# A change to a kernel

A Trainium2 kernel in raw Bass. Each change is traced through the code before it is run; then its result is given, and at the end why.

## The inputs

From the reference program:

~~~python
kernel_name = 'mk_xattn_ffn_d2_seqx_r8_12bbb5'
~~~

The reference program's inputs, by name, type and shape:

~~~text
x: float32 [4, 512, 128]
ctx_1024: float32 [4, 32, 128]
L0_xattn_ln_m_g: float32 [128]
L0_xattn_ln_m_b: float32 [128]
L0_xattn_ln_l_g: float32 [128]
L0_xattn_ln_l_b: float32 [128]
L0_xattn_Wq: float32 [128, 1024]
L0_xattn_Wkv: float32 [128, 2048]
L0_xattn_Wout: float32 [1024, 128]
L0_ffn_router_w: float32 [128, 8]
L0_ffn_router_b: float32 [8]
L0_ffn_w1: float32 [8, 128, 1024]
L0_ffn_w2: float32 [8, 512, 128]
L1_xattn_w_q: float32 [128, 128]
L1_xattn_w_kv: float32 [128, 16]
L1_xattn_w_concat: float32 [128, 128]
L1_ffn_Wr: float32 [128, 8]
L1_ffn_Wg: float32 [8, 128, 256]
L1_ffn_Wu: float32 [8, 128, 256]
L1_ffn_Wd: float32 [8, 256, 128]
~~~

## The kernel

This version passes the check below. Parts that the changes do not touch are left out, as marked.

~~~python
from contextlib import ExitStack
import concourse.bass as bass
from concourse import mybir
F32 = mybir.dt.float32
F32R = mybir.dt.float32r
I32 = mybir.dt.int32
U32 = mybir.dt.uint32
ALU = mybir.AluOpType
ACT = mybir.ActivationFunctionType
AX = mybir.AxisListType
P = 128
BANK = 512
EPS = 1e-5
class Steps:
    def __init__(self, sem, names):
        self.sem, self.names = sem, names
    def at(self, run, name):
        return self.sem, run * len(self.names) + self.names.index(name) + 1
def rounds(background, order, steps, lanes):
    for _ in range(steps):
        for job in background[:lanes]:
            try:
                name = next(job)
            except StopIteration:
                background.remove(job)
                continue
            if name is not None:
                order.append(name)
def build(nc, x, ctx, lnm_g, lnm_b, lnl_g, lnl_b, Wq, Wkv, Wout, rw, rb, w1, w2, cq, ckv, cc, Wr, Wg, Wu, Wd, out):
    B, S, D = x.shape
    M = ctx.shape[1]
    INNER = Wq.shape[1]
    DH = 64
    H = INNER // DH
    E = rw.shape[1]
    F_B = w2.shape[1]
    F_D = Wd.shape[1]
    HC = 16
    DC = D // HC
    TPB = S // P
    NT = B * TPB
    KT = S // P
    TOPS_OF = TPB + 1
    PAIRS = H // 2
    N = B * S
    ROW = D + 2
    TILES_B = (N - E) // P + E
    TILES_D = (2 * N - E) // P + E
    KNOWN = [(B - 1, B), (2, 3, B)]
    FIRST = [(0, *(-(-((w + 1) * k * S - E * (P - 1)) // P) - w for k in KNOWN[w][:-1])) for w in range(2)]
    EARLY = [FIRST[0][1], FIRST[1][1]]
    BEGUN = 2
    LAG = (1, 2)
    GROUP = 4
    RING = 12
    OTS = GROUP + 2
    ALL = B * PAIRS
    assert D == P and B * M == P and S == BANK and HC * M == BANK
    with ExitStack() as stack:
        def sb(name, *shape, dt=F32):
            return stack.enter_context(nc.sbuf_tensor(name, [P, *shape], dt))
        def sem(name):
            return stack.enter_context(nc.semaphore(name))
        X = sb("X", NT, D)
        NRM = sb("NRM", TPB, ROW)
        WC = sb("WC", 4, D)
        WKREP = WC[:, 3, :]
        CTX, CTXN, CT = (WC[:, i, :] for i in range(3))
        STATS = sb("STATS", B, TPB, 6)
        MV = sb("MV", B, TPB, 2)
        RSTD = sb("RSTD", B, TPB)
        NMR = sb("NMR", B, TPB)
        MINUS_HALF = sb("MINUS_HALF", TPB)
        IDENT = sb("IDENT", P)
        ONES = sb("ONES", P)
        GAINS = sb("GAINS", 4)
        GROWS = WC[0:4, 3, :]
        XT = sb("XT", S)
        CTH = sb("CTH", P, dt=F32R)
        CTL = sb("CTL", P, dt=F32R)
        CTRAW = sb("CTRAW", P)
        WOUT = sb("WOUT", PAIRS, D)
        KCH = sb("KCH", PAIRS, P, dt=F32R)
        KCF = sb("KCF", PAIRS, P)
        TOPS = sb("TOPS", TPB, 2, 2)
        TOPT = sb("TOPT", P + 16 * TPB)
        MINUS = sb("MINUS", P, dt=F32R)
        with ExitStack() as queries:
            QF = queries.enter_context(nc.sbuf_tensor("QF", [P, GROUP, S], F32))
            TOPROW = queries.enter_context(nc.sbuf_tensor("TOPROW", [P, GROUP, S], F32R))
        BIG = sb("BIG", 3, KT * INNER)
        V = BIG[:, 1:3, :].rearrange("p k (t n) -> p k t n", t=KT)
        VC = sb("VC", B, PAIRS // GROUP, P)
        PT = sb("PT", 4, KT, S)
        PTT = PT[:, :, :, :].rearrange("p a k n -> p (a k n)").rearrange("p (r t h n) -> p r t h n", r=2, t=KT, h=2)
        PTC = sb("PTC", 2, 2, S)
        WA = PT[:, 0:2, :, :].rearrange("p a k n -> p (a k n)")[:, 0:3 * INNER]
        PSUMS = sb("PSUMS", 2, 2, S)
        ROWS_F = sb("ROWS_F", GROUP + 1, 32)
        REC = sb("REC", S)
        RECS = sb("RECS", S, dt=F32R)
        SPREAD_F = PT[:, 2, 0, :].rearrange("p (a n) -> p a n", a=GROUP)
        MINUS_F = PT[:, 2, 1, 0:P]
        SPREAD = sb("SPREAD", GROUP, P, dt=F32R)
        OT = sb("OT", OTS, S)
        RW = sb("RW", 2, E)
        RB = sb("RB", E)
        RBT = RB[:, :].unsqueeze(1).broadcast_to([P, TPB, E])
        TIE = sb("TIE", TPB, E)
        ROUT = sb("ROUT", 2, 6, TPB, E)
        RSM = sb("RSM", 2, 8, TPB)
        PLACE = sb("PLACE", 2, 3, TPB, E)
        SLOT = sb("SLOT", 2, 2, TPB, dt=I32)
        RUN = sb("RUN", 2, NT + 1, E)
        LOWER = sb("LOWER", P)
        TOKEN = sb("TOKEN", 2 * NT)
        EMPTY = sb("EMPTY", ROW)
        LIST_ROWS = [E * N + TILES_B * P, E * N + TILES_D * P]
        NUMBERS = [sb(f"NUMBERS_{w}", LIST_ROWS[i] // P, dt=I32)[:, :] for i, w in enumerate("bd")]
        LIN = sb("LIN", E * NT)
        INCL = sb("INCL", E, E)
        TAB = sb("TAB", 4, E)
        ROW_OF = sb("ROW_OF", TILES_D, dt=I32)
        DONE = sb("DONE", E)
        NEXT = sb("NEXT", E)
        LINB = sb("LINB", TILES_D)
        W_OF = sb("W_OF", TILES_D, dt=I32)
        KREP = PT[:, 1, 0, 0:P]
        VREP = sb("VREP", B, DC)
        with ExitStack() as first:
            def sb1(name, *shape):
                return first.enter_context(nc.sbuf_tensor(name, [P, *shape], F32R))
            WH = sb1("WH", 3, INNER)
            WL = sb1("WL", 3, INNER)
            XTH = sb1("XTH", 2, S)
            XTL = sb1("XTL", 2, S)
            QH = sb1("QH", 2, S)
            QL = sb1("QL", 2, S)
            KH = sb1("KH", 2, S)
            KL = sb1("KL", 2, S)
        W2ALL = sb("W2ALL", E * F_B)
        SIL = sb("SIL", 3, BANK)
        XGT = sb("XGT", 3, P)
        XG = sb("XG", RING, ROW)
        PASSED = sb("PASSED", TILES_D, E)
        SHIFT = sb("SHIFT", TILES_D, E)
        HAS = sb("HAS", E, NT)
        TAB8 = sb("TAB8", E, E)
        LINROW = sb("LINROW", 2, TILES_D)
        WS = sb("WS", 4, BANK)
        YS = sb("YS", 8, P)
        CMASK = sb("CMASK", HC)
        CMASK4 = sb("CMASK4", 4)
        CTREP = PT[:, 0, 2, :].rearrange("p (b c k) -> p b c k", b=B, c=4)
        C_BUFS = PTC[:, :, :, :].rearrange("p a b n -> p (a b n)")
        KBD = C_BUFS[:, 0:B * P].rearrange("p (b h k) -> p b h k", b=B, h=4)
        TOPC = C_BUFS[:, BANK:2 * BANK].rearrange("p (t c n) -> p t c n", t=TPB, c=4)
        TOPROWC = C_BUFS[:, 2 * BANK:3 * BANK]
        MINUSC = C_BUFS[:, 3 * BANK:3 * BANK + P]
        VBD = C_BUFS[:, 3 * BANK + P:3 * BANK + P + B * 32].rearrange("p (b n) -> p b n", b=B)
        SUMBD = C_BUFS[:, 3 * BANK + P + B * 32:3 * BANK + P + (B + 1) * 32]
        PSUM = stack.enter_context(nc.psum_tensor("PSUM", [P, 8, BANK], F32))
        W1G, W1U = BIG[:, 0, :], BIG[:, 1, :]
        WGUALL = BIG[:, 0, :]
        WDALL = BIG[:, 1, 0:E * 2 * F_D]
        INTS = [PSUMS[:, 0, i, 0:E * NT].bitcast(I32) for i in range(2)]
        TOKEN_INTS = PSUMS[:, 0, 0, E * NT:E * NT + NT].bitcast(I32)
        NORMS = [BIG[:, 2, i * TPB * ROW:(i + 1) * TPB * ROW] for i in range(2 * B - 1)]
        NORM = [NORMS[b].rearrange("p (t n) -> p t n", t=TPB) for b in range(B)]
        NORM2 = [NORMS[B + b].rearrange("p (t n) -> p t n", t=TPB) for b in range(B - 1)] + [NRM[:, :, :]]
        FEAT = [OT[:, b, :] for b in range(B)]
        QT = [NORMS[b][:, 0:S] for b in range(B)]
        OC = PSUMS[:, :, 0, :]
        def dram(name, rows, width):
            return nc.dram_tensor(name, [rows, width], F32, kind="Internal").ap()
        LIST = [dram("lists_b", E * N + TILES_B * P, ROW), dram("lists_d", E * N + TILES_D * P, ROW)]
        RES = [dram("results_b", N + LIST_ROWS[0], D), dram("results_d", 2 * N + LIST_ROWS[1], D)]
# ... lines 178 to 190 left out
        CONST = Steps(sem("consts"), ["ident0", "ident", "half", "ones", "empty", "numbers", "topt", "minus0", "rows0", "spread0",
# ... lines 192 to 199 left out
        RUN_OF = {name: i for i, name in enumerate(runs)}
        LN = Steps(sem("ln"), ["stats", "aggr"])
        LNP = Steps(sem("ln_pool"), ["eps", "less", "rstd", "bias"])
        s_nrm = sem("normed")
        LNB = [Steps(sem(f"ln_{b}"), ["stats", "aggr"]) for b in range(B)]
        LNBP = [Steps(sem(f"ln_pool_{b}"), ["eps", "less", "rstd", "bias"]) for b in range(B)]
# ... lines 206 to 210 left out
        TURN_OF = {name: i + 1 for i, name in enumerate(turns)}
        s_tr = sem("lane_turned")
        CTD = Steps(sem("ctx_dve"), ["ct", "low", "raw"])
        s_cth = sem("ctx_high")
        XTD = Steps(sem("features_dve"), ["feat", "low"])
# ... lines 216 to 242 left out
        TABLES = Steps(sem("tables"), ["has", "used", "mul", "shift", "incl", "incl2", "passed", "moved", "row", "row_of",
                                       "exp", "w_of"])
        EARLY_TABLES = Steps(sem("early_tables"), ["has", "used", "mul", "shift", "incl", "incl2", "passed", "moved", "row",
                                                   "row_of", "exp", "w_of", "done", "next", "base"])
        MID_TABLES = Steps(sem("mid_tables"), EARLY_TABLES.names)
        s_tx, s_xt = sem("list_turned"), sem("list_kept")
        s_ws = sem("expert_weights_kept")
        s_gu, s_sil, s_hid = sem("gate_up"), sem("silu"), sem("hidden")
        s_dn, s_ysc = sem("down"), sem("scaled")
        CMASKS = Steps(sem("masks"), ["one", "from", "head", "topc", "minus0", "minus1", "minus2", "minus3", "minus4"])
        CD = Steps(sem("kv_dve"), ["wk", "ctrep", "krep", "vrep", "mask4"])
        CP = Steps(sem("kv_pe"), ["k", "v"])
        s_kb, s_vb = sem("kb"), sem("vb")
        s_taken = [sem("taken_b"), sem("taken_d")]
        CPP = [Steps(sem(f"c_pe{b}"), ["turn", "q", "top", "topturn", "scores", "sums", "pv", "made"]) for b in range(B)]
        CPA = [Steps(sem(f"c_act{b}"), ["feat", "q", "toprow", "exp0", "exp1"]) for b in range(B)]
        CPD = [Steps(sem(f"c_dve{b}"), ["top0", "top1", "rec", "normed"]) for b in range(B)]
        s_cadd = sem("c_added")
        TAKES_BANKS = {"values", "context_values", "qk", "top", "max_turn", "scores", "context_scores", "context_sums", "spread", "out", "a_turn", "r0_turn", "r0_logits", "r0_run"}
        ITERATION = (
# ... lines 263 to 265 left out
        def put(i, at, name, a):
            beside[i].setdefault(at, []).append((name, a))
# ... lines 268 to 309 left out
        for i in range(ALL):
            for at in ITERATION:
                if at[0] == "s":
                    order.append(("scores", (i, int(at[1]))))
                elif at in ("qk", "mt") and i + 1 < ALL:
                    order.append(("qk" if at == "qk" else "max_turn", i + 1))
                elif at[0] == "t" and i + 1 < ALL:
                    order.append(("top", (i + 1, int(at[1]))))
                elif at[0] == "p":
                    order += [("pv", (i - 1, int(at[1])))] if i else instead[int(at[1])]
                elif at == "rows" and i and i % 2 == 0:
                    order.append(("rows", i - 1))
                else:
# ... lines 323 to 329 left out
        rest += [("one_over", (last, c)) for c in range(1, 4)] + [("context_sums", (last, 1), 4, 2), ("context_add", (last, 1)),
                 ("e_tables", 2), ("masks", 0)]
        rest += [("kv", 0), ("kv_kept", 0), ("spread", GROUP * last, 0, 2), ("spread", GROUP * last + 2, 4, 2), ("ex", 0), ("ex", 1),
                 ("ek", 0), ("ek", 1), ("e_tables", 3), ("out", last, 0, 1), ("add", last), ("ew", 0), ("ew", 1), ("eg", 0), ("r0_stats", b),
                 ("r0_rstd", b), ("kv_spread", 0), ("es", 0), ("ew", 2), ("ex", 2), ("ek", 2), ("eg", 1), ("ed", 0), ("eg", 2), ("r0_out", b),
                 ("r0_turn", b, 4, 1), ("es", 1), ("r0_logits", b, 5, 1), ("r0_top", b), ("ew", 3), ("ed", 1), ("ex", 3), ("r0_hot", b),
                 ("ek", 3), ("r0_run", b, 4, 1), ("r0_slot", b), ("r0_send", b), ("table", 0), ("eg", 3), ("es", 2), ("ew", 4),
                 ("table", 1), ("ev", 0), ("ed", 2), ("table", 2), ("es", 3), ("ex", 4), ("ek", 4), ("table", 3),
                 ("ev", 1), ("eg", 4), ("table", 4), ("ev", 2), ("table", 5), ("es", 4), ("ed", 3),
                 ("ev", 3), ("ed", 4), ("ev", 4)]
        order_a, place, out_at, sums_at = [], 0, {}, {}
# ... lines 341 to 347 left out
        for name, a, *banks in rest:
            order_a.append((name, a, *(banks or (0, 0))))
            if name == "out":
                out_at[a] = order_a[-1][2]
            if name == "context_sums":
                sums_at[a] = order_a[-1][2]
        scored = [(name, a) for name, a, place, banks in order_a if name in ("scores", "context_scores")]
        SCORED = {step: i + 1 for i, step in enumerate(scored)}
        def scores_of(i):
            return SCORED["scores", (i, KT - 1)]
        def context_of(g):
            return SCORED["context_scores", g]
        order_c = [(step.rstrip("01234"), int(step[-1])) for step in (
            "c_stats0 c_scale0 c_norm0 c_stats1 c_scale1 c_feat0 c_stats2 c_scale2 c_norm1 c_q0 c_feat1 c_stats3 "
            "c_norm2 c_top0 c_q1 c_topturn0 c_scores0 c_feat2 c_top1 c_scale3 c_norm3 c_pv0 c_topturn1 c_scores1 "
            "c_feat3 c_proj0 r_stats0 r_scale0 c_pv1 c_q2 r_norm0 c_q3 c_top2 r_turn0 r_logits0 c_topturn2 r_hot0 "
            "r_rest0 c_proj1 r_stats1 c_scores2 r_scale1 r_norm1 r_run0 r_slot0 r_front0 c_top3 r_back0 c_pv2 r_turn1 "
            "c_topturn3 r_logits1 c_scores3 r_hot1 r_rest1 c_proj2 r_stats2 r_run1 r_slot1 r_scale2 c_pv3 r_norm2 "
            "r_turn2 r_front1 r_logits2 r_hot2 r_back1 r_rest2 c_proj3 r_stats3 r_run2 r_scale3 r_norm3 r_slot2 e_tables0 "
            "r_turn3 ew0 ew1 ew2 e_tables1 r_logits3 ex0 ex1 ek0 ek1 r_hot3 r_front2 eg0 ex2 eg1 r_rest3 r_back2 r_run3 es0 ew3 es1 "
            "ew4 ex3 r_slot3 r_front3 r_back3 eh0 ek2 eh1 ek3").split()]
        def rows_done(which, b):
            return s_sent[which][b % 2], 16 * TPB * (which + 1) * (b // 2 + 1)
        def over_e(v):
            return v.unsqueeze(2).broadcast_to([P, TPB, E])
        def stage(which):
            FF, tiles = (F_B, TILES_B) if which == 0 else (F_D, TILES_D)
            return FF, tiles, 0 if which == 0 else TILES_B
        def kept_weights(which, j, n):
            g = stage(which)[2] + j
            return WS[:, 2 * (g % 2) + n, :] if which == 0 else WS[:, g % 4, :]
        def tables_of(which, j):
            level = FIRST[which].index(j)
            steps = (EARLY_TABLES, MID_TABLES)[level] if level < len(FIRST[which]) - 1 else TABLES
            return steps, which if steps is not MID_TABLES else 0
        def table_made(which, j, name):
            steps, run = tables_of(which, j)
            return steps.at(run, name)
        def tile_banks(which, j):
            if which == 0:
                return (3 if j == 1 else 7, (2, 0)[j % 2], (6, 5)[j % 2]) if j < EARLY[0] else (6 + j % 2, (2, 0)[j % 2], 4 + j % 2)
            return (6, 5)[j % 2] if j < 4 else (7, 5)[j % 2], j % 3, (6, 4)[j % 2]
        def fetched(g):
            return s_x[g % 8], 16 * (g // 8 + 1)
        def scattered(g):
            return s_y[g % 8], 16 * (g // 8 + 1)
        def sync_program(sp):
            sp.dma_start(CTX, ctx.rearrange("b m d -> (b m) d")).then_inc(ld_ctx, 16)
            sp.dma_start(X[:, 0:TPB, :], x_v[:, 0]).then_inc(ld_x[0], 16)
            sp.dma_start(WA[:, INNER:2 * INNER], Wkv[:, 0:INNER]).then_inc(ld_wk, 16)
            for i, v in enumerate((lnl_g, lnl_b, lnm_g, lnm_b)):
# ... lines 399 to 429 left out
            for c in range(F_B // P):
                sp.dma_start(W2ALL[:, :].rearrange("p (e c n) -> p c e n", e=E, c=F_B // P)[:, c],
                             w2.rearrange("e (c p) n -> c p e n", p=P)[c]).then_inc(ld_w2, 16)
            def gates_of(first, end):
                sp.dma_start(W1G.rearrange("p (e n) -> p e n", e=E)[:, first:end, :],
                             w1[first:end, :, 0:F_B].rearrange("e p n -> p e n")).then_inc(ld_w1, 16)
            sp.wait_ge(s_sc, context_of(2 * B - 1))
            gates_of(0, E - 1)
            sp.wait_ge(s_sc, len(scored))
            gates_of(E - 1, E)
            for which in range(2):
# ... lines 441 to 476 left out
        def pool_program(pool):
# ... lines 478 to 488 left out
            def constants():
# ... lines 490 to 505 left out
                pool.affine_select(out=ROWS_F[:, GROUP, 0:GROUP], in_=ROWS_F[:, GROUP, 0:GROUP], compare_op=ALU.is_ge, fill=0.0,
                                   base=0, pattern=[[-M, GROUP]], channel_multiplier=1).then_inc(CONST.sem, 1)
                pool.wait_ge(*CONST.at(0, "rows_c1"))
                pool.affine_select(out=ROWS_F[:, GROUP, 0:GROUP], in_=ROWS_F[:, GROUP, 0:GROUP], compare_op=ALU.is_ge, fill=0.0,
                                   base=M - 1, pattern=[[M, GROUP]], channel_multiplier=-1).then_inc(CONST.sem, 1)
                pool.iota(TOKEN_INTS, [[S, B], [1, TPB]], base=0, channel_multiplier=TPB).then_inc(CONST.sem, 1)
                pool.iota(INTS[1][:, :], [[P, E * NT]], base=0, channel_multiplier=0).then_inc(CONST.sem, 1)
                for k in range(2):
                    pool.wait_ge(*CONST.at(0, f"spread{k}"))
# ... lines 515 to 548 left out
            def send(which, b, rows, parts):
                for k, t in parts:
                    pool.indirect_dma_start(
                        LIST[which], bass.IndirectOffsetOnAxis(ap=SLOT[:, b % 2, k, t:t + 1].bitcast(U32), axis=0),
                        rows[k][:, t, :], None).then_inc(s_sent[which][b % 2], 16)
            def scatter(which, j):
                g = stage(which)[2] + j
                pool.wait_ge(s_ysc, g + 1)
                pool.indirect_dma_start(
                    RES[which], bass.IndirectOffsetOnAxis(ap=XG[:, g % RING, D:D + 1].bitcast(U32), axis=0),
                    YS[:, g % 8, :], None).then_inc(s_y[g % 8], 16)
# ... lines 560 to 562 left out
            for name, a, place, banks in order_a:
# ... lines 564 to 582 left out
                elif name == "masks":
                    pool.wait_ge(s_sc, len(scored))
                    pool.memset(CMASK[:, :], 1.0).then_inc(CMASKS.sem, 1)
                    pool.wait_ge(*CMASKS.at(0, "one"))
# ... lines 587 to 628 left out
        def scalar_program(act):
            def normalise(run, j, src, dst, n, made=LNP, normed=s_nrm):
                act.wait_ge(*made.at(run, "bias"))
                for t in range(n):
                    last = act.activation(dst(t), src(t), ACT.Identity, scale=RSTD[:, j, t:t + 1], bias=NMR[:, j, t:t + 1])
                last.then_inc(normed, 1)
            def x_of(b):
                return lambda t: X[:, b * TPB + t, :]
            def nrm(t):
                return NRM[:, t, 0:D]
            normalise(RUN_OF["ctx"], 1, lambda t: CTX, lambda t: CTXN, 1)
            def round_weights(w, ld):
                act.wait_ge(ld, 16)
                act.activation(WH[:, w, :], WA[:, w * INNER:(w + 1) * INNER], ACT.Copy).then_inc(s_wh, 1)
            def round_context_keys(part):
                act.wait_ge(s_kc, part + 1)
                act.activation(KCH[:, part * GROUP:(part + 1) * GROUP, :].rearrange("p n m -> p (n m)"), PSUM[:, 7 - part, :],
                               ACT.Copy).then_inc(s_kch, 1)
            def keep_weights(which, j):
                FF, n_tiles, before = stage(which)
                g = before + j
                if j in FIRST[which]:
                    act.wait_ge(*table_made(which, j, "w_of"))
                if j == 0:
                    act.wait_ge(*((ld_w1, 48) if which == 0 else (ld_d1, 32)))
                if which == 1:
                    act.wait_ge(s_gu, max(g - 3, TILES_B))
                elif g >= 2:
                    act.wait_ge(s_gu, g - 1)
                n = 2 * FF // BANK
                at = act.value_load(W_OF[0:1, j:j + 1], min_val=0, max_val=(E - 1) * BANK)
                act.activation(WS[:, 2 * (g % 2):2 * (g % 2) + 2, :] if which == 0 else WS[:, g % 4:g % 4 + 1, :],
                               BIG[:, 0:n, bass.ds(at, BANK)], ACT.Copy).then_inc(s_ws, 1)
            def silu(which, j):
                FF, n_tiles, before = stage(which)
                g = before + j
                act.wait_ge(s_gu, g + 1)
                if g >= 3:
                    act.wait_ge(s_dn, g - 2)
                act.activation(SIL[:, g % 3, 0:FF], PSUM[:, tile_banks(which, j)[1], 0:FF], ACT.Silu).then_inc(s_sil, 1)
            def experts(which, first):
                n_tiles = stage(which)[1]
                ahead = (2, 3)[which]
                for j in range(first, first + ahead if which == 0 else first):
                    keep_weights(which, j)
                for j in range(first, n_tiles):
                    silu(which, j)
                    if j + ahead < n_tiles:
                        keep_weights(which, j + ahead)
            round_weights(1, ld_wk)
            act.wait_ge(*CTD.at(0, "ct"))
            act.activation(CTH[:, :], CT, ACT.Copy).then_inc(s_cth, 1)
            round_weights(0, ld_wq)
            normalise(RUN_OF["a", 0], 0, x_of(0), nrm, TPB)
            def split_features(b):
                k = b % 2
                act.wait_ge(*XTD.at(b, "feat"))
                if b >= 2:
                    act.wait_ge(s_qk, (b - 1) * PAIRS)
                    act.wait_ge(s_vp, (b - 1) * KT)
                act.activation(XTH[:, k, :], XT[:, :], ACT.Copy).then_inc(s_xth, 1)
# ... lines 690 to 694 left out
            for name, a, place, banks in order_a:
# ... lines 696 to 772 left out
                elif name == "r0_run":
                    act.wait_ge(*RD0.at(a, "diff"))
                    act.activation(ROUT[:, a % 2, 5], ROUT[:, a % 2, 4], ACT.Exp).then_inc(s_re0, 1)
                elif name == "es":
                    silu(0, a)
                elif name == "ew":
                    keep_weights(0, a)
            experts(0, EARLY[0])
            for name, a in order_c:
                if name == "c_norm":
# ... lines 783 to 805 left out
                    act.activation(FEAT[a], PSUM[:, 7, :], ACT.Copy).then_inc(RA1[a].sem, 1)
                    act.wait_ge(s_nrmb[a], 2)
                    act.activation(NORM2[a][:, :, 0:D], NORM[a][:, :, 0:D], ACT.Copy)
                    act.wait_ge(s_jp, 1)
                    act.activation(NORM[a][:, :, D].bitcast(I32), TOKEN[:, a * TPB:(a + 1) * TPB], ACT.Copy)
                    act.activation(NORM2[a][:, :, D].bitcast(I32), TOKEN[:, NT + a * TPB:NT + (a + 1) * TPB], ACT.Copy).then_inc(s_copied, 1)
                elif name == "r_rest":
                    act.wait_ge(*RD1[a].at(0, "diff"))
                    act.activation(RSM[:, a % 2, 3], RSM[:, a % 2, 2], ACT.Exp).then_inc(RA1[a].sem, 1)
                elif name == "ew":
                    keep_weights(1, a)
                elif name == "es":
                    silu(1, a)
            experts(1, BEGUN)
        def vector_program(dve):
            def x_of(b):
                return lambda t: X[:, b * TPB + t, :]
            def features(b, bank):
                dve.wait_ge(s_tr, TURN_OF["a", b])
                dve.wait_ge(s_gk, 1)
                if b > 0:
                    dve.wait_ge(s_xth, b)
                    dve.wait_ge(*XTD.at(b - 1, "low"))
                if b > 2:
                    dve.wait_ge(*RP0.at(b - 3, "logits"))
                dve.tensor_scalar(XT[:, :], PSUM[:, bank, :], GAINS[:, 0:1], GAINS[:, 1:2], ALU.mult, ALU.add).then_inc(XTD.sem, 1)
            def split_features(b):
                k = b % 2
                dve.wait_ge(s_xth, b + 1)
                dve.wait_ge(*XTD.at(b, "feat"))
                dve.tensor_tensor(XTL[:, k, :], XT[:, :], XTH[:, k, :].bitcast(F32), ALU.subtract).then_inc(XTD.sem, 1)
            def mean_and_variance(run, j, src, n, lane=LN, normed=s_nrm):
                if run:
                    dve.wait_ge(normed, run)
                for t in range(n):
                    last = dve.bn_stats(STATS[:, j, t, :], src(t))
                last.then_inc(lane.sem, 1)
                dve.wait_ge(*lane.at(run, "stats"))
                for t in range(n):
                    last = dve.bn_aggr(MV[:, j, t, :], STATS[:, j, t, :])
                last.then_inc(lane.sem, 1)
# ... lines 847 to 852 left out
            def rest_of_weights(w, nth):
                dve.wait_ge(s_wh, nth)
                dve.tensor_tensor(WL[:, w, :], WA[:, w * INNER:(w + 1) * INNER], WH[:, w, :].bitcast(F32), ALU.subtract).then_inc(s_wl, 1)
            def keep_context_keys(part):
                dve.wait_ge(s_kch, part + 1)
                dve.tensor_copy(KCF[:, part * GROUP:(part + 1) * GROUP, :].rearrange("p n m -> p (n m)"),
                                PSUM[:, 7 - part, :]).then_inc(s_kcf, 1)
            dve.wait_ge(s_tr, TURN_OF["ctx"])
            dve.wait_ge(s_gk, 1)
# ... lines 862 to 872 left out
            rest_of_weights(2, 3)
            def first_largest(steps, run, names, vals, top, hot, tmp, tmp2, part):
                if part == 0:
                    dve.tensor_reduce(top, vals, AX.X, ALU.max).then_inc(steps.sem, 1)
                    dve.wait_ge(*steps.at(run, names[0]))
                    dve.tensor_tensor(tmp, vals, over_e(top), ALU.is_equal).then_inc(steps.sem, 1)
                else:
# ... lines 880 to 885 left out
                    dve.tensor_tensor(hot, tmp, over_e(tmp2), ALU.is_equal).then_inc(steps.sem, 1)
            def route(which, step, b, steps, run, rows, bank):
                L, tmp, hot, hot2, L2, ex = (ROUT[:, b % 2, i] for i in range(6))
                top, top2, tmp2, sm, rc, rc2 = (RSM[:, b % 2, i] for i in range(6))
                place_f = RSM[:, b % 2, 6:7 + which]
                place, share = PLACE[:, b % 2, 0], PLACE[:, b % 2, 1:2 + which]
                def after(name):
                    dve.wait_ge(*steps.at(run, name))
                def tell(i):
                    i.then_inc(steps.sem, 1)
# ... lines 896 to 961 left out
            def add_to_x(b, bank, made, added, before):
                xb = X[:, b * TPB:(b + 1) * TPB, :]
                dve.wait_ge(*made)
                if before:
                    dve.wait_ge(*before)
                dve.tensor_tensor(xb, xb, PSUM[:, bank, :].rearrange("p (t n) -> p t n", t=TPB), ALU.add).then_inc(added, 1)
            def tables(which, level, part):
                first = FIRST[which][level]
                steps, run = tables_of(which, first)
# ... lines 971 to 978 left out
                def after(name):
                    dve.wait_ge(*steps.at(run, name))
                def tell(i):
                    i.then_inc(steps.sem, 1)
                if part == "used":
                    dve.wait_ge(s_lin, 1)
                    dve.wait_ge(*CONST.at(0, "incl"))
                    if level:
                        dve.wait_ge(*table_made(which, FIRST[which][level - 1], "base"))
                    elif which == 0:
                        dve.wait_ge(s_qk, ALL)
# ... lines 990 to 1000 left out
                    tell(dve.tensor_reduce(used, has, AX.X, ALU.add))
                elif part == "shift":
                    after("used")
                    tell(dve.tensor_tensor(TAB8[0:1, :, :], INCL[0:1, :, :], used.unsqueeze(1).broadcast_to([1, E, E]), ALU.mult))
# ... lines 1005 to 1009 left out
                    tell(dve.tensor_reduce(incl, TAB8[0:1, :, :], AX.X, ALU.add))
                elif part == "passed":
                    after("incl")
                    if level:
# ... lines 1014 to 1017 left out
                    tell(dve.tensor_tensor(pa, LIN[0:1, 0:n].unsqueeze(2).broadcast_to([1, n, E]),
                                           incl.unsqueeze(1).broadcast_to([1, n, E]), ALU.is_ge))
                elif part == "moved":
                    after("passed")
                    tell(dve.tensor_tensor(sh, pa, shift.unsqueeze(1).broadcast_to([1, n, E]), ALU.mult))
                    after("moved")
                    tell(dve.tensor_reduce(r, sh, AX.X, ALU.add))
                elif part == "rows":
                    after("row")
                    tell(dve.tensor_tensor(ROW_OF[0:1, first:first + n], r, LINB[0:1, 0:n] if level else LIN[0:1, 0:n], ALU.add))
                    tell(dve.tensor_reduce(c, pa, AX.X, ALU.add))
                elif part == "columns":
                    after("exp")
                    tell(dve.tensor_scalar(W_OF[0:1, first:first + n], c, float(E - 1), float(BANK), ALU.min, ALU.mult))
                else:
                    after("incl2")
                    if level:
                        tell(dve.scalar_tensor_tensor(out=DONE[0:1, :], in0=incl, scalar=float(n * P), in1=DONE[0:1, :],
                                                      op0=ALU.min, op1=ALU.add))
                    else:
                        tell(dve.tensor_scalar(DONE[0:1, :], incl, float(n * P), None, ALU.min))
                    after("done")
                    dve.wait_ge(*CONST.at(0, "next"))
                    tell(dve.scalar_tensor_tensor(out=NEXT[0:1, 0:E - 1], in0=DONE[0:1, 1:E], scalar=float(N), in1=DONE[0:1, 0:E - 1],
                                                  op0=ALU.add, op1=ALU.subtract))
                    tell(dve.tensor_scalar(LINB[0:1, 0:stage(which)[1] - end], LIN[0:1, 0:stage(which)[1] - end], DONE[0:1, 0:1], None, ALU.add))
            TABLE_PARTS = ("used", "shift", "passed", "moved", "rows", "columns")
            def keep_x(which, j):
                g = stage(which)[2] + j
                dve.wait_ge(s_tx, g + 1)
                if g >= 3:
                    dve.wait_ge(s_gu, g - 2)
                dve.tensor_copy(XGT[:, g % 3, :], PSUM[:, tile_banks(which, j)[0], 0:P]).then_inc(s_xt, 1)
            def gated(which, j):
                FF, n_tiles, before = stage(which)
                bank = tile_banks(which, j)[1]
                up = PSUM[:, bank + 1, :] if FF == BANK else PSUM[:, bank, FF:2 * FF]
                sl = SIL[:, (before + j) % 3, 0:FF]
                dve.wait_ge(s_sil, before + j + 1)
                dve.tensor_tensor(sl, sl, up, ALU.mult).then_inc(s_hid, 1)
            def scaled(which, j):
                g = stage(which)[2] + j
                dve.wait_ge(s_dn, g + 1)
                if g >= 8:
                    dve.wait_ge(*scattered(g - 8))
                dve.tensor_scalar(YS[:, g % 8, :], PSUM[:, tile_banks(which, j)[2], 0:D], XG[:, g % RING, D + 1:D + 2], None,
                                  ALU.mult).then_inc(s_ysc, 1)
            def experts(which, first):
                n_tiles = stage(which)[1]
                if which == 0:
                    keep_x(which, first)
                    keep_x(which, first + 1)
                for j in range(first, n_tiles + LAG[which]):
                    if which == 1 and j - first < len(TABLE_PARTS):
                        tables(which, 2, TABLE_PARTS[j - first])
                    if j < n_tiles:
                        gated(which, j)
                    if j + 2 < n_tiles:
                        keep_x(which, j + 2)
                    if which == 1 or j >= first + LAG[which]:
                        scaled(which, j - LAG[which])
            for name, a, place, banks in order_a:
                if name == "context_kept":
                    keep_context_keys(a)
                elif name == "counters":
                    dve.wait_ge(*CONST.at(0, "iota2"))
                    dve.tensor_scalar(TOKEN[:, NT:2 * NT], TOKEN_INTS, float(N), None, ALU.add)
                    dve.tensor_copy(TOKEN[:, 0:NT], TOKEN_INTS).then_inc(s_jp, 1)
                    dve.wait_ge(*CONST.at(0, "iota1"))
# ... lines 1087 to 1093 left out
                elif name == "top":
                    i, c = a
                    dve.wait_ge(s_top, TOPS_OF * i + c + 1)
                    if i and c == 0:
                        dve.wait_ge(s_comb, i)
                    if c < TPB:
# ... lines 1100 to 1112 left out
                elif name == "one_over":
# ... lines 1114 to 1120 left out
                    if c == 3:
                        if g == 2 * B - 1:
                            tables(0, 0, "rows")
                        dve.wait_ge(s_rech, g + 1)
                        dve.wait_ge(s_rec, 4 * (g + 1))
# ... lines 1126 to 1179 left out
                elif name == "kv_kept":
# ... lines 1181 to 1184 left out
                    dve.tensor_reduce(CMASK4[:, :], CMASK[:, :].rearrange("p (c h) -> p h c", c=4), AX.X, ALU.add).then_inc(CD.sem, 1)
            experts(0, EARLY[0])
            def take_back(which, k, b):
                xb = X[:, b * TPB:(b + 1) * TPB, :]
                dve.wait_ge(s_back[k][b], 32 if which == 1 and k == 0 else 16)
                if k:
                    dve.wait_ge(s_taken[which], b + 1)
                else:
                    dve.wait_ge(*((s_add, 2 * (b + 1)) if which == 0 else (s_cadd, b + 1)))
                dve.tensor_tensor(xb, xb, PT[:, 2 * k, b, :].rearrange("p (t n) -> p t n", t=TPB), ALU.add).then_inc(s_taken[which], 1)
            for name, a in order_c:
# ... lines 1196 to 1225 left out
                    route(1, "logits", a, RD1[a], 0, [NORM[a], NORM2[a]], 7)
                    route(1, "top", a, RD1[a], 0, [NORM[a], NORM2[a]], 7)
                elif name in ("r_hot", "r_rest", "r_slot"):
                    route(1, name[2:], a, RD1[a], 0, [NORM[a], NORM2[a]], 7)
                elif name == "r_run":
                    route(1, "run", a, RD1[a], 0, [NORM[a], NORM2[a]], 7)
                elif name == "e_tables":
                    for part in TABLE_PARTS + ("done",):
                        tables(1, a, part)
                elif name == "ek":
                    keep_x(1, a)
                elif name == "eh":
                    gated(1, a)
            experts(1, BEGUN)
            for k in range(2):
                for b in range(B):
                    take_back(1, k, b)
        def tensor_program(pe):
            free = {i: None for i in range(8)}
            def claim(*banks):
                for bank in banks:
                    if free[bank]:
                        pe.wait_ge(*free[bank])
            def release(banks, by):
                for bank in banks:
                    free[bank] = by
            def turned(bank, src, n, done):
                claim(bank)
                for t in range(n):
                    last = pe.transpose(PSUM[:, bank, t * P:(t + 1) * P], src(t), IDENT[:, :])
                last.then_inc(done, 1)
            def three(dst, aH, aL, bH, bL):
                pe.matmul(dst, aH, bH, start=True, stop=False)
                pe.matmul(dst, aH, bL, start=False, stop=False)
                return pe.matmul(dst, aL, bH, start=False, stop=True)
            def keep_busy(bank, n):
                claim(bank)
                for _ in range(n):
                    pe.matmul(PSUM[:, bank, :], MINUS[:, :], SPREAD[:, :, :], start=True, stop=True)
            column = [{}, {}]
            def read_column(which, j):
                column[which][j] = pe.value_load(W_OF[0:1, j:j + 1], min_val=0, max_val=(E - 1) * BANK)
            def turn_x(which, j):
                g = stage(which)[2] + j
                bank = tile_banks(which, j)[0]
                pe.wait_ge(*fetched(g))
                claim(bank)
                if j in FIRST[which]:
                    pe.wait_ge(*table_made(which, j, "w_of"))
                    read_column(which, j)
                pe.transpose(PSUM[:, bank, 0:P], XG[:, g % RING, 0:D], IDENT[:, :]).then_inc(s_tx, 1)
                free[bank] = s_xt, g + 1
            def gate_up(which, j):
                FF, n_tiles, before = stage(which)
                g = before + j
                bank = tile_banks(which, j)[1]
                both = (bank, bank + 1) if FF == BANK else (bank,)
                pe.wait_ge(s_xt, g + 1)
                claim(*both)
                pe.wait_ge(s_ws, g + 1)
                for f in range(2 * FF // P):
                    n, c = divmod(f * P, BANK)
                    last = pe.matmul(PSUM[:, bank + n, c:c + P], kept_weights(which, j, n)[:, c:c + P], XGT[:, g % 3, :], start=True, stop=True)
                if j + 1 < n_tiles and j + 1 not in FIRST[which]:
                    read_column(which, j + 1)
                last.then_inc(s_gu, 1)
                release(both, (s_hid, g + 1))
            def down(which, j):
                FF, n_tiles, before = stage(which)
                g, NF = before + j, FF // P
                bank = tile_banks(which, j)[2]
                weights = W2ALL[:, :] if which == 0 else WDALL
                if j == 0:
                    pe.wait_ge(ld_w2 if which == 0 else ld_d2, 16 * NF)
                pe.wait_ge(s_hid, g + 1)
                claim(bank)
                for f in range(NF):
                    last = pe.matmul(PSUM[:, bank, 0:D], SIL[:, g % 3, f * P:(f + 1) * P],
                                     weights[:, f * D:][:, bass.ds(column[which][j], D)], start=f == 0, stop=f == NF - 1)
                last.then_inc(s_dn, 1)
                free[bank] = s_ysc, g + 1
            def experts(which, first):
                n_tiles = stage(which)[1]
                if which == 0:
                    turn_x(which, first)
                    turn_x(which, first + 1)
                for j in range(first, n_tiles + LAG[which]):
                    if j < n_tiles:
                        gate_up(which, j)
                    if j + 2 < n_tiles:
                        turn_x(which, j + 2)
                    if which == 1 or j >= first + LAG[which]:
                        down(which, j - LAG[which])
            pe.wait_ge(*CONST.at(0, "ident"))
            pe.wait_ge(ld_g, 64)
            pe.transpose(PSUM[:, 4, 0:4], GROWS, IDENT[0:4, 0:4]).then_inc(s_gt, 1)
            free[4] = s_gk, 1
            pe.wait_ge(s_nrm, RUN_OF["ctx"] + 1)
            turned(7, lambda t: CTXN, 1, s_tr)
            free[7] = CTD.at(0, "ct")
            pe.wait_ge(ld_ctx, 16)
            turned(5, lambda t: CTX, 1, s_tr)
            free[5] = CTD.at(0, "raw")
            def turn_nrm(run, bank, free_by):
                pe.wait_ge(s_nrm, run + 1)
                turned(bank, lambda t: NRM[:, t, 0:D], TPB, s_tr)
                free[bank] = free_by
            def context_keys(part):
                claim(7 - part)
                for pr in range(part * GROUP, (part + 1) * GROUP):
                    c = slice(pr * P, (pr + 1) * P)
                    last = three(PSUM[:, 7 - part, pr % GROUP * P:(pr % GROUP + 1) * P], WH[:, 1, c], WL[:, 1, c], CTH[:, :], CTL[:, :])
                last.then_inc(s_kc, 1)
                free[7 - part] = s_kcf, part + 1
            pe.wait_ge(s_cth, 1)
            pe.wait_ge(*CTD.at(0, "low"))
# ... lines 1342 to 1344 left out
            for name, a, place, banks in order_a:
# ... lines 1346 to 1363 left out
                elif name == "context_values":
                    for b in range(B):
                        ctx_b = slice(b * M, (b + 1) * M)
                        for step, weights in enumerate((WH, WL)):
                            for p in range(GROUP):
                                last = pe.matmul(
                                    PSUM[p * M:(p + 1) * M, place + b // 2, b % 2 * 2 * P:(b % 2 + 1) * 2 * P].rearrange("p (g n) -> p g n", g=2),
                                    CT[:, ctx_b], weights[:, 2, :].bitcast(F32).rearrange("p (g q n) -> p g q n", g=2, q=GROUP)[:, :, p, :],
                                    start=step == 0, stop=step == 1)
                    last.then_inc(s_vctx, 1)
                    release(mine, (s_vc, 1))
# ... lines 1375 to 1561 left out
            for name, a in order_c:
# ... lines 1563 to 1589 left out
                elif name == "c_scores":
                    claim(0, 1, 2, 3)
                    if a == 0:
                        pe.wait_ge(*CMASKS.at(0, "minus4"))
                    for step in range(2):
                        if step:
                            pe.wait_ge(*CPA[a].at(0, "toprow"))
                        for c in range(4):
                            r = slice(32 * c, 32 * c + 32)
                            last = pe.matmul(PSUM[:, c, :], (KBD[r, a, :, :], MINUSC[r, :])[step], (QT[a][r, :], TOPROWC[r, :])[step],
                                             start=step == 0, stop=step == 1)
                    last.then_inc(CPP[a].sem, 1)
                    free[0] = free[1] = CPA[a].at(0, "exp0")
# ... lines 1603 to 1630 left out
                    last.then_inc(RP1[a].sem, 1)
                    free[7] = RD1[a].at(0, "logits")
                elif name == "r_run":
                    pe.wait_ge(*RD1[a].at(0, "both"))
                    claim(7)
                    both = ROUT[:, a % 2, 5]
                    pe.matmul(PSUM[:, 7, 0:TPB * E], LOWER[:, :], both, start=True, stop=True)
                    pe.matmul(PSUM[:, 7, TPB * E:2 * TPB * E], ONES[:, :], both, start=True, stop=True).then_inc(RP1[a].sem, 1)
                    free[7] = RD1[a].at(0, "place")
                elif name == "ex":
                    turn_x(1, a)
                elif name == "eg":
                    gate_up(1, a)
            experts(1, BEGUN)
        with nc.Block() as block:
            @block.sync
            def _(eng):
                sync_program(eng)
            @block.gpsimd
            def _(eng):
                pool_program(eng)
            @block.scalar
            def _(eng):
                scalar_program(eng)
            @block.vector
            def _(eng):
                vector_program(eng)
            @block.tensor
            def _(eng):
                tensor_program(eng)
_INS = ['x', 'ctx_1024', 'L0_xattn_ln_m_g', 'L0_xattn_ln_m_b', 'L0_xattn_ln_l_g', 'L0_xattn_ln_l_b', 'L0_xattn_Wq',
        'L0_xattn_Wkv', 'L0_xattn_Wout', 'L0_ffn_router_w', 'L0_ffn_router_b', 'L0_ffn_w1', 'L0_ffn_w2', 'L1_xattn_w_q',
        'L1_xattn_w_kv', 'L1_xattn_w_concat', 'L1_ffn_Wr', 'L1_ffn_Wg', 'L1_ffn_Wu', 'L1_ffn_Wd']
def kernel(**inputs):
# ... lines 1665 to 1670 left out
    for name in _INS:
        a = _np.ascontiguousarray(inputs[name])
        arrays[f"in_{name}"] = a
        args.append(nc.dram_tensor(f"in_{name}", a.shape, _mybir.dt.from_np(a.dtype), kind="ExternalInput").ap())
    shape = _np.shape(inputs["x"])
    args.append(nc.dram_tensor("out_x", shape, _mybir.dt.float32, kind="ExternalOutput").ap())
    build(nc, *args)
    return _run(nc, [arrays], core_ids=[0]).results[0]["out_x"]
~~~

## The check

Each version is built for the chip and then run in the instruction-level simulator with its race detector on. The run must end, and the outputs must be finite and agree with the reference within bounds. A version can fail by a data race, a semaphore race, a deadlock, NaN or inf, wrong values, a read of memory that it has not written, or a refusal by the build. The simulator fills memory that was never written with NaN and refuses most reads of bytes that still belong to an earlier tile.

## Change 1, to the kernel above

~~~diff
--- before.py
+++ after.py
@@ -49,7 +49,6 @@
     KNOWN = [(B - 1, B), (2, 3, B)]
     FIRST = [(0, *(-(-((w + 1) * k * S - E * (P - 1)) // P) - w for k in KNOWN[w][:-1])) for w in range(2)]
     EARLY = [FIRST[0][1], FIRST[1][1]]
-    BEGUN = 2
     LAG = (1, 2)
     GROUP = 4
     RING = 12
@@ -357,15 +356,14 @@
             return SCORED["scores", (i, KT - 1)]
         def context_of(g):
             return SCORED["context_scores", g]
-        order_c = [(step.rstrip("01234"), int(step[-1])) for step in (
+        order_c = [(step.rstrip("0123"), int(step[-1])) for step in (
             "c_stats0 c_scale0 c_norm0 c_stats1 c_scale1 c_feat0 c_stats2 c_scale2 c_norm1 c_q0 c_feat1 c_stats3 "
             "c_norm2 c_top0 c_q1 c_topturn0 c_scores0 c_feat2 c_top1 c_scale3 c_norm3 c_pv0 c_topturn1 c_scores1 "
             "c_feat3 c_proj0 r_stats0 r_scale0 c_pv1 c_q2 r_norm0 c_q3 c_top2 r_turn0 r_logits0 c_topturn2 r_hot0 "
             "r_rest0 c_proj1 r_stats1 c_scores2 r_scale1 r_norm1 r_run0 r_slot0 r_front0 c_top3 r_back0 c_pv2 r_turn1 "
             "c_topturn3 r_logits1 c_scores3 r_hot1 r_rest1 c_proj2 r_stats2 r_run1 r_slot1 r_scale2 c_pv3 r_norm2 "
             "r_turn2 r_front1 r_logits2 r_hot2 r_back1 r_rest2 c_proj3 r_stats3 r_run2 r_scale3 r_norm3 r_slot2 e_tables0 "
-            "r_turn3 ew0 ew1 ew2 e_tables1 r_logits3 ex0 ex1 ek0 ek1 r_hot3 r_front2 eg0 ex2 eg1 r_rest3 r_back2 r_run3 es0 ew3 es1 "
-            "ew4 ex3 r_slot3 r_front3 r_back3 eh0 ek2 eh1 ek3").split()]
+            "r_turn3 r_logits3 r_hot3 r_front2 r_rest3 r_back2 r_run3 r_slot3 r_front3 r_back3").split()]
         def rows_done(which, b):
             return s_sent[which][b % 2], 16 * TPB * (which + 1) * (b // 2 + 1)
         def over_e(v):
@@ -386,7 +384,7 @@
         def tile_banks(which, j):
             if which == 0:
                 return (3 if j == 1 else 7, (2, 0)[j % 2], (6, 5)[j % 2]) if j < EARLY[0] else (6 + j % 2, (2, 0)[j % 2], 4 + j % 2)
-            return (6, 5)[j % 2] if j < 4 else (7, 5)[j % 2], j % 3, (6, 4)[j % 2]
+            return (6, 5)[j] if j < 2 else (7, 5)[j % 2], j % 3, (6, 4)[j % 2]
         def fetched(g):
             return s_x[g % 8], 16 * (g // 8 + 1)
         def scattered(g):
@@ -669,7 +667,7 @@
             def experts(which, first):
                 n_tiles = stage(which)[1]
                 ahead = (2, 3)[which]
-                for j in range(first, first + ahead if which == 0 else first):
+                for j in range(first, first + ahead):
                     keep_weights(which, j)
                 for j in range(first, n_tiles):
                     silu(which, j)
@@ -812,11 +810,7 @@
                 elif name == "r_rest":
                     act.wait_ge(*RD1[a].at(0, "diff"))
                     act.activation(RSM[:, a % 2, 3], RSM[:, a % 2, 2], ACT.Exp).then_inc(RA1[a].sem, 1)
-                elif name == "ew":
-                    keep_weights(1, a)
-                elif name == "es":
-                    silu(1, a)
-            experts(1, BEGUN)
+            experts(1, 0)
         def vector_program(dve):
             def x_of(b):
                 return lambda t: X[:, b * TPB + t, :]
@@ -1042,6 +1036,7 @@
                                                   op0=ALU.add, op1=ALU.subtract))
                     tell(dve.tensor_scalar(LINB[0:1, 0:stage(which)[1] - end], LIN[0:1, 0:stage(which)[1] - end], DONE[0:1, 0:1], None, ALU.add))
             TABLE_PARTS = ("used", "shift", "passed", "moved", "rows", "columns")
+            LATER_PARTS = [(1, part) for part in (*TABLE_PARTS, "base")] + [(2, part) for part in TABLE_PARTS]
             def keep_x(which, j):
                 g = stage(which)[2] + j
                 dve.wait_ge(s_tx, g + 1)
@@ -1064,17 +1059,16 @@
                                   ALU.mult).then_inc(s_ysc, 1)
             def experts(which, first):
                 n_tiles = stage(which)[1]
-                if which == 0:
-                    keep_x(which, first)
-                    keep_x(which, first + 1)
+                keep_x(which, first)
+                keep_x(which, first + 1)
                 for j in range(first, n_tiles + LAG[which]):
-                    if which == 1 and j - first < len(TABLE_PARTS):
-                        tables(which, 2, TABLE_PARTS[j - first])
+                    if which == 1 and j < len(LATER_PARTS):
+                        tables(which, *LATER_PARTS[j])
                     if j < n_tiles:
                         gated(which, j)
                     if j + 2 < n_tiles:
                         keep_x(which, j + 2)
-                    if which == 1 or j >= first + LAG[which]:
+                    if j >= first + LAG[which]:
                         scaled(which, j - LAG[which])
             for name, a, place, banks in order_a:
                 if name == "context_kept":
@@ -1232,11 +1226,7 @@
                 elif name == "e_tables":
                     for part in TABLE_PARTS + ("done",):
                         tables(1, a, part)
-                elif name == "ek":
-                    keep_x(1, a)
-                elif name == "eh":
-                    gated(1, a)
-            experts(1, BEGUN)
+            experts(1, 0)
             for k in range(2):
                 for b in range(B):
                     take_back(1, k, b)
@@ -1306,15 +1296,14 @@
                 free[bank] = s_ysc, g + 1
             def experts(which, first):
                 n_tiles = stage(which)[1]
-                if which == 0:
-                    turn_x(which, first)
-                    turn_x(which, first + 1)
+                turn_x(which, first)
+                turn_x(which, first + 1)
                 for j in range(first, n_tiles + LAG[which]):
                     if j < n_tiles:
                         gate_up(which, j)
                     if j + 2 < n_tiles:
                         turn_x(which, j + 2)
-                    if which == 1 or j >= first + LAG[which]:
+                    if j >= first + LAG[which]:
                         down(which, j - LAG[which])
             pe.wait_ge(*CONST.at(0, "ident"))
             pe.wait_ge(ld_g, 64)
@@ -1637,11 +1626,7 @@
                     pe.matmul(PSUM[:, 7, 0:TPB * E], LOWER[:, :], both, start=True, stop=True)
                     pe.matmul(PSUM[:, 7, TPB * E:2 * TPB * E], ONES[:, :], both, start=True, stop=True).then_inc(RP1[a].sem, 1)
                     free[7] = RD1[a].at(0, "place")
-                elif name == "ex":
-                    turn_x(1, a)
-                elif name == "eg":
-                    gate_up(1, a)
-            experts(1, BEGUN)
+            experts(1, 0)
         with nc.Block() as block:
             @block.sync
             def _(eng):
~~~

### Trace

1. The diff, in order.
 - `BEGUN` is removed.
 - `order_c` loses `e_tables1` and every `ew/ex/ek/eg/es/eh` step, but keeps `e_tables0`. `rstrip` drops the digit 4.
 - `tile_banks` for which=1 changes the turn bank of tiles 2 and 3 from 6, 5 to 7, 5.
 - ACT `experts` keeps `ahead` weight tiles for both stages. The ACT handlers go and `experts(1, 0)` is called (WS, SIL, s_ws, s_sil).
 - DVE gains `LATER_PARTS`. `experts` starts with two `keep_x`, runs table parts by `j`, and guards `scaled` (s_xt, s_hid, s_ysc, MID_TABLES, TABLES).
 - PE `experts` starts with two `turn_x` and guards `down` (s_tx, s_gu, s_dn, the free-bank dictionary).

2. Sizes. `B * M == P` and `HC * M == BANK` give M=32, B=4, so TPB=4 and N=2048. The stage-b steps in `rest` reach tile 4, so EARLY[0]=5. That fits E=8: ceil((1536-1016)/128)=5. FIRST[1] is then (0, 8, 16): ceil(1032/128)-1=8 and ceil(2056/128)-1=16. TILES_B=23 and TILES_D=39. For which=1, g=23+j. With `n = 2 * FF // BANK` and the single WS slot, F_D=256.

3. Names. Every remaining `order_c` step ends in 0 to 3, so `rstrip("0123")` and `int(step[-1])` split them correctly. No printed line uses `BEGUN` after the change. Left-out Pool and sync lines cannot be checked for it.

4. Are any which=1 tiles skipped or done twice? Formerly PE did gates 0, 1 and turns 0 to 3 in the list, then began at 2. Now it does turns 0, 1, then j=0: gate 0, turn 2; j=1: gate 1, turn 3; j=2: gate 2, turn 4, down 0; j=36: gate 36, turn 38, down 34; j=38: gate 38, down 36; j=39, 40: down 37, 38. That is 39 of each. DVE mirrors it: keep 0, 1, then gated(j), keep(j+2), scaled(j-2). ACT keeps 0, 1, 2, then silu(j), keep(j+3), the last keep being 38 at j=35. The totals of s_tx, s_xt, s_ws, s_gu, s_sil, s_hid, s_dn and s_ysc are all 62, and each semaphore rises in tile order.

5. Can `scaled` and `down` guards disagree? Both use `j >= first + LAG[which]`. With first=0 and LAG 2 they start at j=2. For which=0, LAG is 1 and the condition is the old one.

6. Turn banks. Tiles 0, 1 use 6, 5; then 7, 5, 7, 5. Tile 2 claims bank 7, whose entry is `RD1[3].at(0, "place")` from r_run3, the last printed bank-7 release in `order_c`. Tile 3 claims bank 5 through s_xt 25 (tile 1). Tile 4 claims bank 7 through s_xt 26. Down of tile 0 claims bank 6 through s_xt 24, and down of tile 2 claims it through s_ysc 24. Gates use 0, 1, 2, so steady state has disjoint roles: gates 0-2, turns 5 and 7, downs 4 and 6. PE, ACT and DVE meet in a bank only in sequence: s_gu, then silu, then s_sil, then gated, then s_hid, which the next gate claims.

7. WS reuse. `keep_weights` waits `s_gu >= max(g - 3, TILES_B)`. For j=0, 1, 2 and 3 that is 23, so all stage-b gates have finished before slots 3, 0, 1, 2 are written. For j=4, g=27, slot 3, the wait is 24, which is gate 0. At j=38, g=61, the wait is 58, the gate of g=57. The reuse is closed at both ends.

8. XGT and SIL reuse. `keep_x` of g=23 waits s_gu 21, meaning g=20 was consumed; g=26 waits 24. `silu` of g=23 waits s_dn 21, and g=26 waits 24. PE issues that down(0) in iteration 2, before gate 3, so silu(3) can be reached.

9. Does the cross-engine loop stall at its start? PE turns 0 and 1 need fetched rows, which need the level-0 tables, and `e_tables0` still stands in `order_c`. ACT then keeps 0 to 2, waiting `w_of` of EARLY_TABLES run 1. Gate 0 waits s_xt 24 and s_ws 24, both available. DVE iteration 0 runs a table part, then waits s_sil 24, which needs only gate 0. DVE keep 2 waits s_tx 26, and PE sends it right after gate 0. At j=2, keep 4 needs turn 4, whose bank 7 was freed by keep 2 in DVE iteration 0. No engine waits here on something placed behind its own wait.

10. Level 1 tables. `LATER_PARTS` has 7+6=13 entries. j=0..5 run used, shift, passed, moved, rows, columns; j=6 runs `base`, which falls to the `else` branch just as `done` did. The order of increments matches the fifteen names of MID_TABLES. First user of `w_of`: ACT keep 8 after silu(5). DVE issues columns at the head of iteration 5, before gated(5), needing only earlier work. PE turn 8 is in iteration 6, and keep_x(8) is in DVE iteration 6, after columns. Fetching tile 8 needs `row_of`, produced at j=4, before keep_x(8) is awaited. The sync fetch lines are left out, so exact placement there is unseen.

11. Level 2. `used` waits MID `base`, issued at j=6; it runs at j=7. rows is at j=11 and columns at j=12. ACT keep 16 follows silu(13), and PE turn 16 is in iteration 14. DVE keep_x(16) comes in iteration 14 as well. A dependence cycle could come from a table part after the first keep_x for its tiles; neither level has one.

12. Could the delayed parts overwrite live data? Columns writes W_OF[8:16] if n is the level's tile count, as `float(n * P)` and the slice indicate; tile readers from 8 wait `w_of`. PE reads column 7 in gate 6 and skips 8 in gate 7, since turn_x(8) already read it. LINB is read at level 1 by j=4 and rewritten at j=6 on the same engine after semaphore-gated successors of that read. Level 2 waits `base` before beginning. The n, RUN and scratch views of `tables` are left out.

13. RUN now holds batch 3 before level 1 is computed. RUN has NT+1 indexed entries per which, so a later batch adds entries rather than replacing any; the reading slice is unseen. Tiles counted by level 1 depend on the first three batches, which finished earlier.

14. Registers and operands. No new operand form is added: the same activation, tensor and transpose lines run at new places. ACT `value_load` follows its `w_of` wait at 0, 8 and 16; tiles 1 and 2 read entries of the same completed table.

15. Weighing. The change removes the interleaving of early expert tiles with routing and spreads the level-1 tables over the expert loop. The riskiest new access is the tile-8 read of W_OF and ROW_OF. The read of W_OF is covered by `if j in FIRST[which]` with `table_made(..., "w_of")`, and the parts at j=0..5 precede the first blocking keep_x(8). Residual risk lies in the unseen sync order: a load placed behind tile 8's fetch could stall. The forecast is a pass.

Verdict before the run: it passes the check (chance of passing: 88 in 100).

### Result

The version passed the check. It also gave the right result on a Trainium2 chip.

## Why change 1 passed

A near version deadlocked:

~~~text
DeadlockException: Deadlock detected!
simulate(): machine quiescent with 5 timeline(s) still parked — deadlock:
  Core 0: DVE is stuck at I-6069 (EventSemaphore, just before kernel.py:993): mid_tables (Sem224) is 12 and must be >= 15. Everything found on this core that adds to it has run; DVE I-6057 (TensorScalarPtr, kernel.py:1025) is the last in program order.
  Core 0: PL is stuck at I-1976 (RegisterMove, just before kernel.py:555): scaled (Sem232) is 27 and must be >= 28. DVE I-6080 (TensorScalarPtr, kernel.py:1057) would add 1, but comes 7 instructions after I-6069, where DVE is stuck; 34 more instructions would add to it.
[cut]
~~~

From that version to this one:

~~~diff
--- before.py
+++ after.py
@@ -1037,4 +1037,5 @@
                     tell(dve.tensor_scalar(LINB[0:1, 0:stage(which)[1] - end], LIN[0:1, 0:stage(which)[1] - end], DONE[0:1, 0:1], None, ALU.add))
             TABLE_PARTS = ("used", "shift", "passed", "moved", "rows", "columns")
+            LATER_PARTS = [(1, part) for part in (*TABLE_PARTS, "base")] + [(2, part) for part in TABLE_PARTS]
             def keep_x(which, j):
                 g = stage(which)[2] + j
@@ -1062,6 +1063,6 @@
                 keep_x(which, first + 1)
                 for j in range(first, n_tiles + LAG[which]):
-                    if which == 1 and j < 2 * len(TABLE_PARTS):
-                        tables(which, 1 + j // len(TABLE_PARTS), TABLE_PARTS[j % len(TABLE_PARTS)])
+                    if which == 1 and j < len(LATER_PARTS):
+                        tables(which, *LATER_PARTS[j])
                     if j < n_tiles:
                         gated(which, j)
~~~

The easiest place to break is the level-1 bookkeeping. `order_c` drops `e_tables1`, which ran `TABLE_PARTS + ("done",)`. Its seventh part fell to the final `else` of `tables` and made the steps `done`, `next` and `base`.

Level 2 starts `used` with `dve.wait_ge(*table_made(which, FIRST[which][level - 1], "base"))`, which is `mid_tables` at 15, the last of fifteen names. `LATER_PARTS` keeps it right: `(*TABLE_PARTS, "base")` puts seven level-1 parts at j=0 to 6, so `used` of level 2 comes at j=7, after all 15 increments have been issued on the same engine.

The near version ran `tables(which, 1 + j // len(TABLE_PARTS), TABLE_PARTS[j % len(TABLE_PARTS)])`: six parts per level and no `else` part. At j=6 it entered level 2 with the semaphore at 12 (`w_of`). The message says just this: "mid_tables (Sem224) is 12 and must be >= 15", with every adder found already run. Pool's wait for `scaled` at 28 follows from it: 23 stage-b tiles plus the four scaled at j=2 to 5 give 27, and tile 4 is scaled at j=6, behind the stuck wait.

The deciding rule, that a wait for increments made on the same engine needs enough of them placed before it, comes from the code and the message.

The trace in hindsight. The forecast was right. Steps 10 and 11 decided it: the `base` part at j=6 falls to the `else` branch, completes the fifteen names of `MID_TABLES`, and level 2 `used` waits for it at j=7. Step 15 names tile 8's read as the riskiest access, although the near version broke at the `base` wait that step 11 closed.



Steps 10 and 15 left the sync fetch order open, and steps 12 and 13 the unprinted views in `tables`. The pass and the correct chip result settle these for the tested inputs. Step 13's account of how `RUN` is read rested on left-out lines.

To carry over. When a table computation is moved from one place into a per-iteration schedule, list every part the old call ran, including one reached only by an `else`, and compare the increments made with the value the next level waits for.
